# A change to a kernel

A Trainium2 kernel in Tile for eight cores. Each change is traced through the code before it is run; then its result is given, and at the end why.

## The inputs

From the reference program:

~~~python
kernel_name = 'mk_adj_ffn_d2_adj_r2_99be3e'
~~~

The reference program's inputs, by name, type and shape, before any split over the cores:

~~~text
x: bfloat16 [32, 256, 128]
adj: bfloat16 [256, 256]
L0_gnn_bias_in: bfloat16 [256, 128]
L0_gnn_bias_out: bfloat16 [256, 128]
L0_gnn_gate_w_in: bfloat16 [128, 1]
L0_gnn_gate_b_in: bfloat16 [256, 1]
L0_gnn_gate_w_out: bfloat16 [128, 1]
L0_gnn_gate_b_out: bfloat16 [256, 1]
L0_gnn_loop_gate: bfloat16 [128, 1]
L0_ffn_W1: bfloat16 [128, 512]
L0_ffn_b1: bfloat16 [512]
L0_ffn_Wg: bfloat16 [512, 8]
L0_ffn_bg: bfloat16 [8]
L0_ffn_Wd: bfloat16 [8, 512, 128]
L0_ffn_bd: bfloat16 [8, 128]
L1_gnn_Wg0: bfloat16 [128, 128]
L1_gnn_bg0: bfloat16 [128]
L1_gnn_Wg1: bfloat16 [128, 128]
L1_gnn_bg1: bfloat16 [128]
L1_gnn_Wih: bfloat16 [4, 512, 128]
L1_gnn_Whh: bfloat16 [4, 512, 128]
L1_gnn_bih: bfloat16 [4, 512]
L1_gnn_bhh: bfloat16 [4, 512]
L1_ffn_router_w: bfloat16 [8, 128]
L1_ffn_w1: bfloat16 [8, 341, 128]
L1_ffn_w2: bfloat16 [8, 128, 341]
L1_ffn_w3: bfloat16 [8, 341, 128]
~~~

## The kernel

This version passes the check below.

~~~python
import concourse.bass as bass
import concourse.tile as tile
from concourse import mybir
from concourse.masks import make_identity
BF = mybir.dt.bfloat16
F32 = mybir.dt.float32
AF = mybir.ActivationFunctionType
OP = mybir.AluOpType
AX = mybir.AxisListType
NB = 4
BUFS = {"Ym": 2, "sg": 2, "tg": 2, "cn": 2, "v": 2, "tcn": 2, "ht": 2, "xg": 3, "sa": 3, "hm": 3, "a1": 2, "a2": 2}
GROUPS = ((0, 1), (2, 3))
def input_shard_spec():
    return {"x": (("core_a", "core_b", "hbm"), None, None)}
def kernel(tc, ins, outs):
    nc = tc.nc
    x, adj, out = ins["x"], ins["adj"], outs[0]
    from contextlib import ExitStack
    with ExitStack() as es:
        cp = es.enter_context(tc.tile_pool(name="const", bufs=1))
        wks = [es.enter_context(tc.tile_pool(name="work%d" % g, bufs=2)) for g in range(2)]
        sms = [es.enter_context(tc.tile_pool(name="small%d" % g, bufs=2)) for g in range(2)]
        cur = [0]
        class _P:
            def __init__(self, pools):
                self.pools = pools
            def tile(self, shape, dt, name, tag):
                tag = tag or name
                g = cur[0]
                return self.pools[g].tile(
                    shape, dt, name="%s_g%d" % (name, g), tag=tag, bufs=BUFS.get(tag, 1))
        wk, sm = _P(wks), _P(sms)
        pps = [es.enter_context(tc.tile_pool(name="ps%d" % g, bufs=2, space=bass.MemoryType.PSUM)) for g in range(2)]
        pbig = es.enter_context(tc.tile_pool(name="psb", bufs=4, space=bass.MemoryType.PSUM))
        nc.scalar.preload_act_table_set("gelu_and_others")
        def ps(shape, dt=F32):
            return pps[cur[0]].tile(shape, dt, name="ps_g%d" % cur[0], tag="ps")
        def pb(shape, dt=F32):
            return pbig.tile(shape, dt, name="psb_t", tag="psb")
        idf = cp.tile([128, 128], F32, name="idf")
        make_identity(nc, idf[:])
        idb = cp.tile([128, 128], BF, name="idb")
        nc.vector.tensor_copy(idb[:], idf[:])
        mhalf = cp.tile([128, 4], F32, name="mhalf")
        nc.gpsimd.memset(mhalf[:], -0.5)
        gb3 = cp.tile([128, 2, 3], BF, name="gb3")
        nc.gpsimd.memset(gb3[:], 0.0)
        zero = cp.tile([64, 128], BF, name="zero")
        nc.gpsimd.memset(zero[:], 0.0)
        desc = cp.tile([128, 4, 8], F32, name="desc")
        nc.gpsimd.iota(
            desc[:], pattern=[[0, 4], [-1, 8]], base=8, channel_multiplier=0, allow_small_or_imprecise_dtypes=True
        )
        ones_c = cp.tile([128, 1], BF, name="ones_c")
        nc.gpsimd.memset(ones_c[:], 1.0)
        ind = cp.tile([8, 4], BF, name="ind")
        nc.gpsimd.memset(ind[:], 0.0)
        for o in (0, 4):
            nc.gpsimd.affine_select(
                out=ind[:], in_=ind[:], compare_op=OP.not_equal, fill=0.5, base=-o,
                pattern=[[-1, 4]], channel_multiplier=1,
            )
        nc.gpsimd.tensor_scalar(out=ind[:, 2:3], in0=ind[:, 2:3], scalar1=2.0, scalar2=None, op0=OP.mult)
        xs = cp.tile([128, NB, 2, 128], BF, name="xs")
        for g in range(2):
            nc.sync.dma_start(
                out=xs[:, 2 * g : 2 * g + 2], in_=x[2 * g : 2 * g + 2].rearrange("b (p t) d -> p b t d", t=2)
            )
        adjN = cp.tile([128, 2, 256], BF, name="adjN")
        nc.scalar.dma_start(out=adjN[:], in_=adj.rearrange("(t p) s -> p t s", p=128))
        gw3t = cp.tile([128, 3], BF, name="gw3t")
        for j, nm in enumerate(("L0_gnn_gate_w_in", "L0_gnn_gate_w_out", "L0_gnn_loop_gate")):
            nc.scalar.dma_start(out=gw3t[:, j : j + 1], in_=ins[nm][:, :])
        gw3 = gw3t[:]
        for j, nm in enumerate(("L0_gnn_gate_b_in", "L0_gnn_gate_b_out")):
            nc.sync.dma_start(out=gb3[:, :, j], in_=ins[nm].rearrange("(p t) o -> p (t o)", t=2))
        bin_ = cp.tile([128, 2, 128], BF, name="bin_")
        bout = cp.tile([128, 2, 128], BF, name="bout")
        nc.sync.dma_start(out=bin_[:], in_=ins["L0_gnn_bias_in"].rearrange("(p t) d -> p t d", t=2))
        nc.sync.dma_start(out=bout[:], in_=ins["L0_gnn_bias_out"].rearrange("(p t) d -> p t d", t=2))
        rows = cp.tile([16, 128], BF, name="rows")
        nc.sync.dma_start(out=rows[0:4, :], in_=ins["L0_ffn_b1"].rearrange("(g h) -> g h", h=128))
        nc.sync.dma_start(out=rows[4:12, :], in_=ins["L1_ffn_router_w"][:, :])
        W1 = cp.tile([128, 512], BF, name="W1")
        nc.sync.dma_start(out=W1[:], in_=ins["L0_ffn_W1"][:, :])
        Wg = cp.tile([128, 4, 8], BF, name="Wg")
        nc.sync.dma_start(out=Wg[:], in_=ins["L0_ffn_Wg"].rearrange("(k p) e -> p k e", p=128))
        bgB = cp.tile([128, 8], BF, name="bgB")
        nc.sync.dma_start(out=bgB[:], in_=ins["L0_ffn_bg"][:].partition_broadcast(128))
        WihT = cp.tile([128, 4, 4, 128], BF, name="WihT")
        WhhT = cp.tile([128, 4, 4, 128], BF, name="WhhT")
        nc.sync.dma_start_transpose(
            out=WihT[:].rearrange("d p g h -> d (p g h)"), in_=ins["L1_gnn_Wih"].rearrange("p j h -> (p j) h"))
        nc.sync.dma_start_transpose(
            out=WhhT[:, 1:4].rearrange("d p g h -> d (p g h)"),
            in_=ins["L1_gnn_Whh"][1:4].rearrange("p j h -> (p j) h"))
        Wd = cp.tile([128, 4, 8, 128], BF, name="Wd")
        for k in range(4):
            nc.sync.dma_start(
                out=Wd[:, k], in_=ins["L0_ffn_Wd"][:, k * 128 : (k + 1) * 128, :].rearrange("e p c -> p e c")
            )
        bdr = cp.tile([8, 128], BF, name="bdr")
        nc.sync.dma_start(out=bdr[:], in_=ins["L0_ffn_bd"][:, :])
        bg0r = cp.tile([1, 128], BF, name="bg0r")
        nc.sync.dma_start(out=bg0r[:], in_=ins["L1_gnn_bg0"].rearrange("(o h) -> o h", o=1))
        bg1B = cp.tile([128, 128], BF, name="bg1B")
        nc.sync.dma_start(out=bg1B[:], in_=ins["L1_gnn_bg1"][:].partition_broadcast(128))
        G0 = cp.tile([128, 128], BF, name="G0")
        G1 = cp.tile([128, 128], BF, name="G1")
        nc.sync.dma_start(out=G0[:], in_=ins["L1_gnn_Wg0"][:, :])
        nc.sync.dma_start(out=G1[:], in_=ins["L1_gnn_Wg1"][:, :])
        brow = cp.tile([8, 4, 128], BF, name="brow")
        nc.sync.dma_start(out=brow[0:4], in_=ins["L1_gnn_bih"].rearrange("p (g h) -> g p h", h=128))
        nc.sync.dma_start(out=brow[4:8], in_=ins["L1_gnn_bhh"].rearrange("p (g h) -> g p h", h=128))
        w1T = cp.tile([128, 2728], BF, name="w1T")
        w3T = cp.tile([128, 2728], BF, name="w3T")
        wtl = cp.tile([128, 2, 16], BF, name="wtl")
        w2T = cp.tile([128, 3, 1024], BF, name="w2T")
        w2f = ins["L1_ffn_w2"].rearrange("e c h -> (e c) h")
        HOFF = (0, 128, 213)
        for j, (t, nm) in enumerate(((w1T, "L1_ffn_w1"), (w3T, "L1_ffn_w3"))):
            f = ins[nm].rearrange("e h c -> (e h) c")
            nc.sync.dma_start_transpose(out=t[:, 0:2720], in_=f[0:2720, :])
            nc.sync.dma_start_transpose(out=wtl[:, j], in_=f[2712:2728, :])
        for k in range(3):
            nc.sync.dma_start_transpose(out=w2T[:, k], in_=w2f[:, HOFF[k] : HOFF[k] + 128])
        for j, t in enumerate((w1T, w3T)):
            nc.sync.dma_start(out=t[:, 2720:2728], in_=wtl[:, j, 8:16])
        nc.sync.dma_start(
            out=w2T[0:43, 2].rearrange("p (a b) -> p a b", b=128),
            in_=zero[0:43].unsqueeze(1).broadcast_to([43, 8, 128]))
        adjT = cp.tile([128, 2, 256], BF, name="adjT")
        atp = pb([128, 2, 256], BF)
        for mt in range(2):
            for tt in range(2):
                nc.tensor.transpose(atp[:, mt, tt * 128 : (tt + 1) * 128], adjN[:, tt, mt::2], idb[:])
        nc.scalar.copy(adjT[:], atp[:])
        rps = pb([128, 16], BF)
        nc.tensor.transpose(rps[:, 0:12], rows[0:12, :], idb[0:12, 0:12])
        colf = cp.tile([128, 16], F32, name="colf")
        nc.scalar.copy(colf[:, 0:12], rps[:, 0:12])
        b1c = colf[:, 0:4]
        rwT = colf[:, 4:12]
        rsp = pb([1, 256])
        for m in range(2):
            nc.tensor.matmul(rsp[:], lhsT=ones_c[:], rhs=adjT[:, m], start=m == 0, stop=m == 1)
        rsum = cp.tile([1, 2, 256], BF, name="rsum")
        for b in range(2):
            nc.scalar.copy(rsum[:, b], rsp[:])
        x1 = cp.tile([128, NB, 2, 128], F32, name="x1")
        x2 = cp.tile([128, NB, 2, 128], F32, name="x2")
        x3 = cp.tile([128, NB, 2, 128], F32, name="x3")
        def layernorm(src, tag, dt=BF):
            st = sm.tile([128, 4, 6], F32, name="st", tag="st")
            mv = sm.tile([128, 4, 2], F32, name="mv", tag="mv")
            for i in range(4):
                nc.vector.bn_stats(st[:, i], src[:, i])
                nc.vector.bn_aggr(mv[:, i], st[:, i])
            ve = sm.tile([128, 4], F32, name="ve", tag="ve")
            nc.gpsimd.tensor_scalar(out=ve[:], in0=mv[:, :, 1], scalar1=1e-5, scalar2=None, op0=OP.add)
            rs = sm.tile([128, 4], F32, name="rs", tag="rs")
            nc.gpsimd.tensor_tensor(out=rs[:], in0=ve[:], in1=mhalf[:], op=OP.pow)
            xn = wk.tile([128, 4, 128], dt, name="xn" + tag, tag="xn" + tag)
            for i in range(4):
                nc.vector.tensor_scalar(
                    out=xn[:, i], in0=src[:, i], scalar1=mv[:, i, 0:1], scalar2=rs[:, i : i + 1],
                    op0=OP.subtract, op1=OP.mult,
                )
            return xn
        def transpose4(src, tag):
            tp = ps([128, 4, 128], BF)
            for i in range(4):
                nc.tensor.transpose(tp[:, i], src[:, i], idb[:])
            t = wk.tile([128, 4, 128], BF, name="T" + tag, tag="T" + tag)
            nc.vector.tensor_copy(t[:], tp[:])
            return t
        def bc(ap, n):
            return ap.unsqueeze(2).broadcast_to([128, 4, n])
        def first_hot(L, m, tag):
            w = sm.tile([128, 4, 8], F32, name="w" + tag, tag="w" + tag)
            nc.vector.tensor_tensor(out=w[:], in0=L[:], in1=bc(m[:], 8), op=OP.is_equal)
            nc.vector.tensor_tensor(out=w[:], in0=w[:], in1=desc[:], op=OP.mult)
            wm = sm.tile([128, 4], F32, name="wm" + tag, tag="wm" + tag)
            nc.vector.tensor_reduce(out=wm[:], in_=w[:], axis=AX.X, op=OP.max)
            nc.vector.tensor_tensor(out=w[:], in0=w[:], in1=bc(wm[:], 8), op=OP.is_equal)
            return w
        def exps(L, m, tag):
            d = sm.tile([128, 4, 8], F32, name="d" + tag, tag="d" + tag)
            nc.vector.tensor_tensor(out=d[:], in0=L[:], in1=bc(m[:], 8), op=OP.subtract)
            t = sm.tile([128, 4, 8], F32, name="t" + tag, tag="t" + tag)
            nc.scalar.activation(t[:], d[:], AF.Tanh, scale=0.5)
            den = sm.tile([128, 4, 8], F32, name="de" + tag, tag="de" + tag)
            nc.vector.tensor_scalar(out=den[:], in0=t[:], scalar1=-1.0, scalar2=1.0, op0=OP.mult, op1=OP.add)
            nc.vector.reciprocal(den[:], den[:])
            nc.vector.scalar_tensor_tensor(
                out=t[:], in0=t[:], scalar=1.0, in1=den[:], op0=OP.add, op1=OP.mult
            )
            z = sm.tile([128, 4], F32, name="z" + tag, tag="z" + tag)
            nc.vector.reduce_sum(z[:], t[:], axis=AX.X)
            return t, z
        st = [dict() for _ in GROUPS]
        def tok(t, g):
            return t[:, 2 * g : 2 * g + 2].rearrange("p b t d -> p (b t) d")
        def gnn0(g):
            cur[0] = g
            src = tok(xs, g)
            xn = layernorm(src, "a")
            xnT = transpose4(xn, "a")
            gl = ps([128, 4, 3])
            for i in range(4):
                nc.tensor.matmul(gl[:, i], lhsT=xnT[:, i], rhs=gw3, start=True, stop=True)
            s = sm.tile([128, 4, 3], F32, name="s", tag="s")
            nc.vector.tensor_tensor(
                out=s[:].rearrange("p (b t) k -> p b t k", b=2),
                in0=gl[:].rearrange("p (b t) k -> p b t k", b=2),
                in1=gb3[:].unsqueeze(1).broadcast_to([128, 2, 2, 3]), op=OP.add,
            )
            nc.scalar.activation(s[:], s[:], AF.Tanh, scale=0.5)
            nc.vector.tensor_scalar(out=s[:], in0=s[:], scalar1=0.5, scalar2=0.5, op0=OP.mult, op1=OP.add)
            s12 = sm.tile([128, 4], F32, name="s12", tag="s12")
            nc.vector.tensor_tensor(out=s12[:], in0=s[:, :, 0], in1=s[:, :, 1], op=OP.add)
            mp = [pb([128, 2, 128]) for _ in range(2)]
            xnv = xn[:].rearrange("p (b t) d -> p b t d", b=2)
            for nt in range(2):
                for m in range(2):
                    nc.tensor.matmul(
                        mp[nt][:], lhsT=adjT[:, m, nt::2], rhs=xnv[:, :, m],
                        start=m == 0, stop=m == 1,
                    )
            pr = wk.tile([128, 4, 4, 128], BF, name="pr", tag="pr")
            acc = ps([128, 4, 128])
            for i in range(4):
                b, nt = divmod(i, 2)
                nc.vector.tensor_scalar(out=pr[:, i, 0], in0=xn[:, i], scalar1=s[:, i, 2:3], scalar2=None, op0=OP.mult)
                nc.scalar.activation(pr[:, i, 3], mp[nt][:, b], AF.Copy, scale=s12[:, i : i + 1])
                nc.scalar.activation(pr[:, i, 1], bin_[:, nt], AF.Copy, scale=s[:, i, 0:1])
                nc.vector.tensor_scalar(out=pr[:, i, 2], in0=bout[:, nt], scalar1=s[:, i, 1:2], scalar2=None, op0=OP.mult)
                for j in range(4):
                    nc.tensor.matmul(acc[:, i], lhsT=idb[:], rhs=pr[:, i, j], start=j == 0, stop=j == 3)
            nc.vector.scalar_tensor_tensor(
                out=tok(x1, g), in0=acc[:], scalar=0.0, in1=src, op0=OP.max, op1=OP.add)
        def ffn0(g):
            cur[0] = g
            xn = layernorm(tok(x1, g), "b")
            xT = transpose4(xn, "b")
            HT = wk.tile([128, 4, 512], BF, name="HT", tag="HT")
            for k in range(4):
                hp = pb([128, 512])
                nc.tensor.matmul(hp[:], lhsT=W1[:, k * 128 : (k + 1) * 128],
                                 rhs=xT[:].rearrange("p a b -> p (a b)"), start=True, stop=True)
                nc.scalar.activation(HT[:, k], hp[:], AF.Gelu, bias=b1c[:, k : k + 1])
            lp = ps([128, 4, 8])
            for i in range(4):
                for k in range(4):
                    nc.tensor.matmul(lp[:, i], lhsT=HT[:, k, i * 128 : (i + 1) * 128], rhs=Wg[:, k],
                                     start=k == 0, stop=k == 3)
            L = sm.tile([128, 4, 8], F32, name="L0", tag="L0")
            nc.vector.tensor_tensor(out=L[:], in0=lp[:], in1=bgB[:].unsqueeze(1).broadcast_to([128, 4, 8]), op=OP.add)
            m = sm.tile([128, 4], F32, name="m0", tag="m0")
            nc.vector.reduce_max(m[:], L[:], axis=AX.X)
            _, z = exps(L, m, "0")
            nc.vector.reciprocal(z[:], z[:])
            w = first_hot(L, m, "0")
            gt = sm.tile([128, 4, 8], F32, name="gt0", tag="gt0")
            nc.vector.tensor_tensor(out=gt[:], in0=w[:], in1=bc(z[:], 8), op=OP.mult)
            gtT = ps([8, 4, 128])
            for i in range(4):
                nc.tensor.transpose(gtT[:, i], gt[:, i], idf[:])
            gTs = wk.tile([8, 4, 128], BF, name="gTs", tag="gTs")
            nc.scalar.copy(gTs[:], gtT[:])
            accp = ps([128, 4, 128])
            for i in range(4):
                Ym = wk.tile([128, 8, 128], BF, name="Ym", tag="Ym")
                for half in range(2):
                    yp = pb([128, 4, 128])
                    for k in range(4):
                        nc.tensor.matmul(yp[:], lhsT=HT[:, k, i * 128 : (i + 1) * 128],
                                         rhs=Wd[:, k, half * 4 : half * 4 + 4], start=k == 0, stop=k == 3)
                    if half == 0:
                        nc.vector.tensor_tensor(
                            out=Ym[:, 0:4], in0=yp[:],
                            in1=gt[:, i, 0:4].unsqueeze(2).broadcast_to([128, 4, 128]), op=OP.mult)
                    else:
                        for e in range(4):
                            nc.scalar.activation(Ym[:, 4 + e], yp[:, e], AF.Copy, scale=gt[:, i, 4 + e : 5 + e])
                nc.tensor.matmul(accp[:, i], lhsT=gTs[:, i], rhs=bdr[:], start=True, stop=False, skip_group_check=True)
                for e in range(8):
                    nc.tensor.matmul(accp[:, i], lhsT=idb[:], rhs=Ym[:, e], start=False, stop=e == 7,
                                     skip_group_check=True)
            nc.vector.tensor_tensor(out=tok(x2, g), in0=accp[:], in1=tok(x1, g), op=OP.add)
        def gcn(g):
            cur[0] = g
            xn = layernorm(tok(x2, g), "c")
            zp = ps([128, 2, 256])
            for b in range(2):
                for m in range(2):
                    nc.tensor.matmul(zp[:, b], lhsT=xn[:, b * 2 + m], rhs=adjT[:, m], start=m == 0, stop=m == 1)
            zT = wk.tile([128, 512], BF, name="zT", tag="zT")
            nc.vector.tensor_copy(zT[:], zp[:].rearrange("p a b -> p (a b)"))
            hp = ps([128, 512])
            nc.tensor.matmul(hp[:], lhsT=G0[:], rhs=zT[:], start=True, stop=False)
            nc.tensor.matmul(hp[:], lhsT=bg0r[:], rhs=rsum[:].rearrange("p a b -> p (a b)"), start=False, stop=True)
            h1 = wk.tile([128, 512], BF, name="h1", tag="h1")
            nc.scalar.activation(h1[:], hp[:], AF.Relu)
            h1v = h1[:].rearrange("p (b t) -> p b t", b=2)
            up = ps([128, 4, 128])
            for i in range(4):
                nc.tensor.matmul(up[:, i], lhsT=h1v[:, i // 2, i % 2 :: 2], rhs=G1[:], start=True, stop=True)
            u = wk.tile([128, 4, 128], BF, name="u", tag="u")
            nc.vector.tensor_tensor(out=u[:], in0=up[:], in1=bg1B[:].unsqueeze(1).broadcast_to([128, 4, 128]), op=OP.add)
            h2p = ps([128, 2, 256])
            for b in range(2):
                for m in range(2):
                    nc.tensor.matmul(h2p[:, b], lhsT=u[:, b * 2 + m], rhs=adjT[:, m], start=m == 0, stop=m == 1)
            hh = wk.tile([128, 2, 256], BF, name="hh", tag="hh")
            nc.scalar.activation(hh[:], h2p[:], AF.Relu)
            st[g]["h"] = hh
        def halve_weights():
            for t, p0 in ((WihT, 0), (WhhT, 1)):
                nc.vector.tensor_scalar(out=t[:, p0:, 0:2], in0=t[:, p0:, 0:2], scalar1=0.5, scalar2=None, op0=OP.mult)
                nc.vector.tensor_scalar(out=t[:, p0:, 3], in0=t[:, p0:, 3], scalar1=0.5, scalar2=None, op0=OP.mult)
        def half_up(t):
            nc.vector.tensor_scalar(out=t, in0=t, scalar1=0.5, scalar2=0.5, op0=OP.mult, op1=OP.add)
        def lstm(g):
            cur[0] = g
            hin = st[g]["h"]
            h2 = cp.tile([128, 2, 256], BF, name="h2_%d" % g)
            for p in range(1, 5):
                nw = 256 // p
                n = 2 * nw
                C = None
                hs = None
                for s in range(p):
                    src = (hin if p == 1 else h2)[:, :, s : s + (nw - 1) * p + 1 : p]
                    fl = s > 0
                    sg = wk.tile([128, 4, 2, nw], BF, name="sg", tag="sg")
                    if p == 1:
                        banks = ((0,), (2,), (3,))
                    elif p == 4:
                        banks = ((0, 1, 2, 3),)
                    else:
                        banks = ((0, 1), (2, 3)) if fl else ((0,), (2, 3))
                    for gates in banks:
                        g0, ng = gates[0], len(gates)
                        zp = ps([128, ng, 2, nw])
                        nc.tensor.matmul(
                            zp[:].rearrange("p g b w -> p g (b w)"), lhsT=brow[:, p - 1],
                            rhs=ind[:, g0 : g0 + ng].unsqueeze(2).broadcast_to([8, ng, n]),
                            start=True, stop=False, skip_group_check=True)
                        for j, gate in enumerate(gates):
                            nc.tensor.matmul(zp[:, j], lhsT=WihT[:, p - 1, gate], rhs=src, start=False, stop=not fl,
                                             skip_group_check=True)
                        if fl:
                            for j, gate in enumerate(gates):
                                nc.tensor.matmul(zp[:, j], lhsT=WhhT[:, p - 1, gate], rhs=hs, start=False, stop=True,
                                                 skip_group_check=True)
                        nc.scalar.activation(sg[:, g0 : g0 + ng], zp[:], AF.Tanh)
                    half_up(sg[:, 0:2] if fl else sg[:, 0])
                    cn = wk.tile([128, 2, nw], BF, name="cn", tag="cn")
                    if fl:
                        v = wk.tile([128, 2, nw], BF, name="v", tag="v")
                        nc.vector.tensor_tensor(out=v[:], in0=sg[:, 1], in1=C[:], op=OP.mult)
                    nc.vector.tensor_tensor(out=cn[:], in0=sg[:, 0], in1=sg[:, 2], op=OP.mult)
                    if fl:
                        nc.vector.tensor_tensor(out=cn[:], in0=v[:], in1=cn[:], op=OP.add)
                    C = cn
                    tcn = wk.tile([128, 2, nw], BF, name="tcn", tag="tcn")
                    nc.scalar.activation(tcn[:], C[:], AF.Tanh)
                    half_up(sg[:, 3])
                    if s == p - 1:
                        dst = h2[:, :, p - 1 : p - 1 + (nw - 1) * p + 1 : p]
                    else:
                        ht = wk.tile([128, 2, nw], BF, name="ht", tag="ht")
                        dst = ht[:]
                        hs = dst
                    nc.vector.tensor_tensor(out=dst, in0=sg[:, 3], in1=tcn[:], op=OP.mult)
            hT = ps([128, 4, 128], BF)
            for i in range(4):
                nc.tensor.transpose(hT[:, i], h2[:, i // 2, i % 2 :: 2], idb[:])
            nc.vector.tensor_tensor(out=tok(x3, g), in0=hT[:], in1=tok(x2, g), op=OP.add)
        osb = cp.tile([128, NB, 2, 128], BF, name="osb")
        def router(g):
            cur[0] = g
            xn = layernorm(tok(x3, g), "d", F32)
            tp = ps([128, 4, 128])
            for i in range(4):
                nc.tensor.transpose(tp[:, i], xn[:, i], idf[:])
            xT32 = wk.tile([128, 4, 128], F32, name="xT32", tag="xT32")
            nc.vector.tensor_copy(xT32[:], tp[:])
            xT = wk.tile([128, 512], BF, name="xTm", tag="xTm")
            nc.scalar.copy(xT[:], tp[:].rearrange("p a b -> p (a b)"))
            lp = ps([128, 4, 8])
            for i in range(4):
                nc.tensor.matmul(lp[:, i], lhsT=xT32[:, i], rhs=rwT, start=True, stop=True)
            L = sm.tile([128, 4, 8], F32, name="L1", tag="L1")
            nc.vector.tensor_copy(L[:], lp[:])
            m = sm.tile([128, 4], F32, name="m1", tag="m1")
            nc.vector.reduce_max(m[:], L[:], axis=AX.X)
            E, z = exps(L, m, "1")
            o1 = first_hot(L, m, "1")
            L2 = sm.tile([128, 4, 8], F32, name="L2", tag="L2")
            nc.vector.scalar_tensor_tensor(out=L2[:], in0=o1[:], scalar=-3.0e38, in1=L[:], op0=OP.mult, op1=OP.add)
            m2 = sm.tile([128, 4], F32, name="m2", tag="m2")
            nc.vector.reduce_max(m2[:], L2[:], axis=AX.X)
            o2 = first_hot(L2, m2, "2")
            nc.vector.tensor_tensor(out=o2[:], in0=o2[:], in1=E[:], op=OP.mult)
            e2 = sm.tile([128, 4], F32, name="e2", tag="e2")
            nc.vector.reduce_sum(e2[:], o2[:], axis=AX.X)
            nc.vector.scalar_tensor_tensor(out=z[:], in0=z[:], scalar=1e-9, in1=e2[:], op0=OP.mult, op1=OP.add)
            nc.vector.tensor_scalar(out=z[:], in0=z[:], scalar1=1.0, scalar2=None, op0=OP.add)
            nc.vector.reciprocal(z[:], z[:])
            gt = sm.tile([128, 4, 8], F32, name="gt1", tag="gt1")
            nc.vector.tensor_tensor(out=gt[:], in0=o1[:], in1=o2[:], op=OP.add)
            nc.vector.tensor_tensor(out=gt[:], in0=gt[:], in1=bc(z[:], 8), op=OP.mult)
            gtT = ps([8, 4, 128])
            for i in range(4):
                nc.tensor.transpose(gtT[:, i], gt[:, i], idf[:])
            gTs = wk.tile([8, 512], BF, name="gTm", tag="gTm")
            nc.scalar.copy(gTs[:], gtT[:].rearrange("p a b -> p (a b)"))
            gB = wk.tile([128, 8, 512], BF, name="gB", tag="gB")
            for e in range(8):
                nc.sync.dma_start(out=gB[:, e], in_=gTs[e : e + 1, :].unsqueeze(1).broadcast_to([1, 128, 512]))
            st[g]["xT"], st[g]["gB"] = xT, gB
        def moe(g):
            cur[0] = g
            xT, gB = st[g]["xT"], st[g]["gB"]
            acc = ps([128, 512])
            steps = [(e, k) for e in range(8) for k in range(3)]
            p1s, hms, xgs = {}, {}, {}
            def issue_p1(j):
                e, k = steps[j]
                p1 = pb([128, 512])
                o = e * 341 + HOFF[k]
                nc.tensor.matmul(p1[:], lhsT=w1T[:, o : o + 128], rhs=xT[:], start=True, stop=True)
                a = wk.tile([128, 512], BF, name="sa", tag="sa")
                nc.scalar.activation(a[:], p1[:], AF.Silu)
                p1s[j] = a
            def issue_w2(j):
                e, k = steps[j]
                nc.tensor.matmul(acc[:], lhsT=w2T[:, k, e * 128 : (e + 1) * 128], rhs=hms[j][:],
                                 start=j == 0, stop=j == len(steps) - 1, skip_group_check=True)
            def issue_xg(e):
                xg = wk.tile([128, 512], BF, name="xg", tag="xg")
                eng = nc.vector if e % 2 == 0 else nc.gpsimd
                eng.tensor_tensor(out=xg[:], in0=gB[:, e], in1=xT[:], op=OP.mult)
                xgs[e] = xg
            issue_p1(0)
            issue_xg(0)
            issue_xg(1)
            for j, (e, k) in enumerate(steps):
                if j + 1 < len(steps):
                    issue_p1(j + 1)
                p3 = pb([128, 512])
                o = e * 341 + HOFF[k]
                nc.tensor.matmul(p3[:], lhsT=w3T[:, o : o + 128], rhs=xgs[e][:], start=True, stop=True)
                hm = wk.tile([128, 512], BF, name="hm", tag="hm")
                nc.vector.tensor_tensor(out=hm[:], in0=p3[:], in1=p1s[j][:], op=OP.mult)
                hms[j] = hm
                if k == 2 and e + 2 < 8:
                    issue_xg(e + 2)
                if j > 0:
                    issue_w2(j - 1)
            issue_w2(len(steps) - 1)
            yT = wk.tile([128, 512], F32, name="yT", tag="yT")
            nc.scalar.copy(yT[:], acc[:])
            yp = ps([128, 4, 128])
            for i in range(4):
                nc.tensor.transpose(yp[:, i], yT[:, i * 128 : (i + 1) * 128], idf[:])
            nc.vector.tensor_tensor(out=tok(osb, g), in0=yp[:], in1=tok(x3, g), op=OP.add)
        every = cp.tile([128, 2, 8, 512], BF, name="every")
        def finish(g):
            with tc.collective(replica_groups=[list(range(8))], shared_outs=[every[:, g]], sems=1) as cc:
                (recv,) = cc.sems
                cc.remote_dma_broadcast_einops(
                    every[:, g], osb[:, 2 * g : 2 * g + 2].rearrange("p b t d -> p (b t d)"), remote_sem=recv,
                    repeat="R p f -> S p R f")
                cc.wait_inc(recv, 16, acquire=[every[:, g]])
            ov = out.rearrange("(r q b) (p t) d -> p q r b (t d)", r=8, q=2, t=2)
            for r in range(8):
                (nc.sync if r % 2 == 0 else nc.scalar).dma_start(
                    out=ov[:, g, r], in_=every[:, g, r].rearrange("p (b f) -> p b f", b=2))
        gnn0(0)
        gnn0(1)
        ffn0(0)
        gcn(0)
        halve_weights()
        lstm(0)
        ffn0(1)
        gcn(1)
        lstm(1)
        router(0)
        moe(0)
        finish(0)
        router(1)
        moe(1)
        finish(1)
~~~

## The check

Each version is built for the chip and then run in the instruction-level simulator with its race detector on. The run must end, and the outputs must be finite and agree with the reference within bounds. A version can fail by a data race, a semaphore race, a deadlock, NaN or inf, wrong values, a read of memory that it has not written, or a refusal by the build. The simulator fills memory that was never written with NaN and refuses most reads of bytes that still belong to an earlier tile. Tile gives a tile its slot at its first write; tiles of one tag take their slots in the order in which the code first writes them, while other ready work may be reordered; a deadlock over slots is found when the kernel is built.

## Change 1, to the kernel above

~~~diff
--- before.py
+++ after.py
@@ -53,13 +53,15 @@
         )
         ones_c = cp.tile([128, 1], BF, name="ones_c")
         nc.gpsimd.memset(ones_c[:], 1.0)
-        ind = cp.tile([8, 4], BF, name="ind")
+        ind = cp.tile([128, 4], BF, name="ind")
         nc.gpsimd.memset(ind[:], 0.0)
         for o in (0, 4):
             nc.gpsimd.affine_select(
                 out=ind[:], in_=ind[:], compare_op=OP.not_equal, fill=0.5, base=-o,
                 pattern=[[-1, 4]], channel_multiplier=1,
             )
+        brow = cp.tile([128, 4, 128], BF, name="brow")
+        nc.gpsimd.memset(brow[:], 0.0)
         nc.gpsimd.tensor_scalar(out=ind[:, 2:3], in0=ind[:, 2:3], scalar1=2.0, scalar2=None, op0=OP.mult)
         xs = cp.tile([128, NB, 2, 128], BF, name="xs")
         for g in range(2):
@@ -109,7 +111,6 @@
         G1 = cp.tile([128, 128], BF, name="G1")
         nc.sync.dma_start(out=G0[:], in_=ins["L1_gnn_Wg0"][:, :])
         nc.sync.dma_start(out=G1[:], in_=ins["L1_gnn_Wg1"][:, :])
-        brow = cp.tile([8, 4, 128], BF, name="brow")
         nc.sync.dma_start(out=brow[0:4], in_=ins["L1_gnn_bih"].rearrange("p (g h) -> g p h", h=128))
         nc.sync.dma_start(out=brow[4:8], in_=ins["L1_gnn_bhh"].rearrange("p (g h) -> g p h", h=128))
         w1T = cp.tile([128, 2728], BF, name="w1T")
@@ -156,10 +157,8 @@
             for i in range(4):
                 nc.vector.bn_stats(st[:, i], src[:, i])
                 nc.vector.bn_aggr(mv[:, i], st[:, i])
-            ve = sm.tile([128, 4], F32, name="ve", tag="ve")
-            nc.gpsimd.tensor_scalar(out=ve[:], in0=mv[:, :, 1], scalar1=1e-5, scalar2=None, op0=OP.add)
             rs = sm.tile([128, 4], F32, name="rs", tag="rs")
-            nc.gpsimd.tensor_tensor(out=rs[:], in0=ve[:], in1=mhalf[:], op=OP.pow)
+            nc.gpsimd.scalar_tensor_tensor(out=rs[:], in0=mv[:, :, 1], scalar=1e-5, in1=mhalf[:], op0=OP.add, op1=OP.pow)
             xn = wk.tile([128, 4, 128], dt, name="xn" + tag, tag="xn" + tag)
             for i in range(4):
                 nc.vector.tensor_scalar(
@@ -245,7 +244,7 @@
             xT = transpose4(xn, "b")
             HT = wk.tile([128, 4, 512], BF, name="HT", tag="HT")
             for k in range(4):
-                hp = pb([128, 512])
+                hp = ps([128, 512])
                 nc.tensor.matmul(hp[:], lhsT=W1[:, k * 128 : (k + 1) * 128],
                                  rhs=xT[:].rearrange("p a b -> p (a b)"), start=True, stop=True)
                 nc.scalar.activation(HT[:, k], hp[:], AF.Gelu, bias=b1c[:, k : k + 1])
@@ -345,7 +344,7 @@
                         zp = ps([128, ng, 2, nw])
                         nc.tensor.matmul(
                             zp[:].rearrange("p g b w -> p g (b w)"), lhsT=brow[:, p - 1],
-                            rhs=ind[:, g0 : g0 + ng].unsqueeze(2).broadcast_to([8, ng, n]),
+                            rhs=ind[:, g0 : g0 + ng].unsqueeze(2).broadcast_to([128, ng, n]),
                             start=True, stop=False, skip_group_check=True)
                         for j, gate in enumerate(gates):
                             nc.tensor.matmul(zp[:, j], lhsT=WihT[:, p - 1, gate], rhs=src, start=False, stop=not fl,
@@ -424,7 +423,7 @@
         def moe(g):
             cur[0] = g
             xT, gB = st[g]["xT"], st[g]["gB"]
-            acc = ps([128, 512])
+            acc = ps([128, 4, 128])
             steps = [(e, k) for e in range(8) for k in range(3)]
             p1s, hms, xgs = {}, {}, {}
             def issue_p1(j):
@@ -437,8 +436,10 @@
                 p1s[j] = a
             def issue_w2(j):
                 e, k = steps[j]
-                nc.tensor.matmul(acc[:], lhsT=w2T[:, k, e * 128 : (e + 1) * 128], rhs=hms[j][:],
-                                 start=j == 0, stop=j == len(steps) - 1, skip_group_check=True)
+                for i in range(4):
+                    nc.tensor.matmul(acc[:, i], lhsT=hms[j][:, i * 128 : (i + 1) * 128],
+                                     rhs=w2T[:, k, e * 128 : (e + 1) * 128],
+                                     start=j == 0, stop=j == len(steps) - 1, skip_group_check=True)
             def issue_xg(e):
                 xg = wk.tile([128, 512], BF, name="xg", tag="xg")
                 eng = nc.vector if e % 2 == 0 else nc.gpsimd
@@ -461,12 +462,7 @@
                 if j > 0:
                     issue_w2(j - 1)
             issue_w2(len(steps) - 1)
-            yT = wk.tile([128, 512], F32, name="yT", tag="yT")
-            nc.scalar.copy(yT[:], acc[:])
-            yp = ps([128, 4, 128])
-            for i in range(4):
-                nc.tensor.transpose(yp[:, i], yT[:, i * 128 : (i + 1) * 128], idf[:])
-            nc.vector.tensor_tensor(out=tok(osb, g), in0=yp[:], in1=tok(x3, g), op=OP.add)
+            nc.vector.tensor_tensor(out=tok(osb, g), in0=acc[:], in1=tok(x3, g), op=OP.add)
         every = cp.tile([128, 2, 8, 512], BF, name="every")
         def finish(g):
             with tc.collective(replica_groups=[list(range(8))], shared_outs=[every[:, g]], sems=1) as cc:
@@ -489,8 +485,8 @@
         gcn(1)
         lstm(1)
         router(0)
+        router(1)
         moe(0)
         finish(0)
-        router(1)
         moe(1)
         finish(1)
~~~

### Trace

1. The diff, hunk by hunk.
   - `ind` grows from [8, 4] to [128, 4]. `brow` becomes [128, 4, 128], moves up, and gets `nc.gpsimd.memset(brow[:], 0.0)`.
   - The old `brow` allocation is removed; its two DMAs stay.
   - `layernorm`: tile `ve` and two gpsimd instructions become one `nc.gpsimd.scalar_tensor_tensor` writing `rs`.
   - `ffn0`: `hp` moves from tag `psb` (4 banks, shared) to tag `ps` (2 banks per group).
   - `lstm`: the rhs broadcast becomes `[128, ng, n]`.
   - `moe`: `acc` becomes [128, 4, 128]. `issue_w2` swaps operands and issues four matmuls per step.
   - `moe` tail: `yT`, the copy, the `yp` transposes are removed; the add reads `acc`.
   - `router(1)` moves ahead of `moe(0)`.

2. `ind` and `brow`. Do rows 8 to 127 add anything to the bias matmul? The memset zeroes `ind` over 128 partitions. The select value is p - j - o, and fill 0.5 lands where it is zero: p = j for o = 0 (rows 0 to 3), p = j + 4 for o = 4 (rows 4 to 7). Later rows stay 0. `brow` rows 8 to 127 are 0 from the memset, and the DMAs fill 0:4 and 4:8 afterwards. The DMAs overlap the memset, and Tile tracks that write-after-write. The contraction over 128 rows gives the same sum as over 8, and no row is unwritten. The doubling of column 2 still covers all rows. Both lhsT [128, 128] and rhs [128, ng, n] have 128 partitions. This closes.

3. `layernorm`. The new instruction computes (mv + 1e-5) pow -0.5: op0 add with the scalar, then op1 pow with `mhalf`. The old pair computed the same. `mv[:, :, 1]` is [128, 4] with step 2, `mhalf` is [128, 4], and `rs` is [128, 4] F32, all in SBUF, so the ban on GpSimd touching PSUM does not apply. `mv` is written by four `bn_aggr` calls on VectorE first. Whether this instruction form is accepted on GpSimd is not stated by the Trainium skill; the two ALU operations themselves are those already run there. A small residual doubt about the build remains.

4. `hp` in `ffn0`. Can tag `ps` run out of slots? Each pool has two. Order in one `ffn0`: tp, hp0, hp1, hp2, hp3, lp, gtT, accp. tp is released after the copy to `T`. Each hp is read by one Gelu and released: hp2 waits for hp0's Gelu, hp3 for hp1's. None needs a later tile of the tag. `lp` takes a slot after hp2 and its accumulation reads `HT` and `Wg`. `accp` stays open while `yp` uses `psb`, so nothing else asks for `ps` meanwhile. Bank size: 512 fp32 is one 2 KiB bank. No cycle.

5. Moved `router(1)`. It uses pools of group 1: `work1` (`xTm`, `gTm`, `gB` among others), `small1` and `ps1`. `moe(0)` reads `st[0]["xT"]` and `st[0]["gB"]`, from `work0`. `x3` of group 1 is written by `lstm(1)` earlier. During `moe(0)`, its `acc` holds a `ps0` slot and nothing else asks `ps0`. No slot or name crosses groups in the `work`, `small` and `ps` pools. This closes. PSUM stays 2 + 2 + 4 = 8 banks.

6. Swapped operands in `issue_w2`. lhsT = `hms[j][:, i*128:(i+1)*128]`: 128 hidden rows, 128 tokens. rhs = `w2T[:, k, e*128:(e+1)*128]`: 128 hidden rows, 128 channels. The output is [tokens, channels], as `tok(osb, g)` needs, with i indexing (b t) just as `tp[:, i]` did when `xT` was made. So removing the transposes keeps the layout. The final add takes one PSUM input (`acc`) and one SBUF input. The `hm` ring of 3 is read by `issue_w2(j - 1)` after hm j is written, so at most two are live. The shapes close.

7. Start flags in `issue_w2`. `acc` is [128, 4, 128] F32, exactly 2 KiB per partition, so all four slices share one bank. Each output covers 128 partitions, so all four quadrants. The flag is `start=j == 0` for each i. Does one slice's start disturb another slice whose sum is still open? The Trainium skill's PSUM page says a first matmul clears the written bits of the whole bank on the quadrants touched, leaving data; a later matmul without the flag overwrites where the bit is clear.
   - j = 0, i = 0: bank cleared; columns 0-127 written, bits set.
   - j = 0, i = 1: bank cleared, so bits 0-127 drop; columns 128-255 set.
   - j = 0, i = 2: bits 128-255 drop; columns 256-383 set.
   - j = 0, i = 3: bits 256-383 drop; columns 384-511 set.
   - j = 1, i = 0: no start, bits clear, so step 1's product overwrites step 0's. Same for i = 1 and 2. For i = 3 the bit is set, so it adds.
   - j = 2 (middle steps alike): all bits set, all add.
   - j = 23: adds, then the result is read.
   Slices 0, 1, 2 therefore hold the sum over steps 1 to 23; slice 3 holds 0 to 23.

8. Do the other slice-wise groups in one bank suffer the same? In `gnn0`, `for j in range(4)` sits inside the i loop, so a slice is complete before the next start. `accp` in `ffn0` runs its bias and eight e terms per i likewise. `lstm` uses one start over the whole `zp`. In `moe` alone the i loop is inside the j loop, so four groups are open together. `skip_group_check=True` leaves the group check off for these, so a refusal from it is not expected.

9. Size of the loss. Step 0 is e = 0, k = 0: hidden units 0 to 127 of 341 of expert 0, from `HOFF[0]` = 0. With k = 2 starting at 213 and its first 43 rows of w2 zeroed, nothing else supplies those units. Every token of slices 0, 1 and 2 whose top two include expert 0 loses roughly a third of that expert's hidden units. Tokens not routed there have gate 0 in `gB[:, 0]`, so they lose nothing. About a quarter of tokens would be hit if routing is even. The values stay finite: the overwritten data are ordinary products. The residual `x3` dilutes the error, so tolerance is the one way to escape.

10. Weighing. The bias widening, slot moves and reordering close. The GpSimd three-operand form is a slight build doubt. The bank-wide clearing in `issue_w2` is certain on every schedule, since TensorE matmuls land in program order and the simulator follows the written bits. It raises no error by itself. The forecast is finite outputs that disagree with the reference through the lost step-0 term in three of four slices of both groups.

Verdict before the run: it gives wrong values (chance of passing: 7 in 100).

### Result

The version was refused by the build.

~~~text
ValueError: I-239: Engine Pool is invalid for TensorScalarPtr instruction. Must be DVE. A scalar_tensor_tensor runs only on the Vector engine (DVE), and the compiler refuses the program. Use nc.vector.scalar_tensor_tensor
~~~

## Trying a fix

Step 3 left the form open: I-239 refuses `layernorm`'s `nc.gpsimd.scalar_tensor_tensor` on Pool. `pow` must stay in a form already accepted there, so `rs` is filled in place, without `ve`. Step 7's bank clearing sits behind the refusal; `issue_w2` needs one start, at j = 0, i = 0.

~~~diff
--- before.py
+++ after.py
@@ -159,5 +159,6 @@
                 nc.vector.bn_aggr(mv[:, i], st[:, i])
             rs = sm.tile([128, 4], F32, name="rs", tag="rs")
-            nc.gpsimd.scalar_tensor_tensor(out=rs[:], in0=mv[:, :, 1], scalar=1e-5, in1=mhalf[:], op0=OP.add, op1=OP.pow)
+            nc.gpsimd.tensor_scalar(out=rs[:], in0=mv[:, :, 1], scalar1=1e-5, scalar2=None, op0=OP.add)
+            nc.gpsimd.tensor_tensor(out=rs[:], in0=rs[:], in1=mhalf[:], op=OP.pow)
             xn = wk.tile([128, 4, 128], dt, name="xn" + tag, tag="xn" + tag)
             for i in range(4):
@@ -440,5 +441,5 @@
                     nc.tensor.matmul(acc[:, i], lhsT=hms[j][:, i * 128 : (i + 1) * 128],
                                      rhs=w2T[:, k, e * 128 : (e + 1) * 128],
-                                     start=j == 0, stop=j == len(steps) - 1, skip_group_check=True)
+                                     start=j == 0 and i == 0, stop=j == len(steps) - 1, skip_group_check=True)
             def issue_xg(e):
                 xg = wk.tile([128, 512], BF, name="xg", tag="xg")
~~~

Both Pool forms already pass in the base kernel, and the in-place `pow` reads only its own elements, so the refusal should go. In `moe`, the first matmul clears the bank's bits; slices 1 to 3 find them clear and overwrite, and steps 1 to 23 add in all four slices. Space shrinks by `ve`. What remains is a fault in the wider bias matmul or the moved `router(1)` that the refusal hid, which the trace makes unlikely. Chance of passing: 89 in 100.

The patched version passed the check.

The run confirms that the build accepts the patched kernel and the check passes; it was not run on a chip. The patch removes the refused call and the extra starts, but gives up the fused `layernorm` instruction. The start hunk was not tested alone. The message names `nc.vector.scalar_tensor_tensor`, untried here with `pow`. "Space shrinks by `ve`" is false of the patch, since the failing version already had no `ve`.

## Why change 1 failed

The rule comes from the message: a `scalar_tensor_tensor` runs only on the Vector engine, whatever its ALU operations. Before the change, separate Pool `tensor_scalar` and `tensor_tensor` calls kept `layernorm` within it.

The second rule is the PSUM page's: a start clears the written bits of the whole bank on the quadrants touched. The single-output matmul into `acc` had kept one group there; four slices open at once in one bank cannot each have a start of their own.

On a chip. The build refuses this version, so no program exists and nothing reaches a chip.

The trace in hindsight. Step 3 went wrong in its weighing. It left acceptance of the form open, then leaned on "the two ALU operations themselves are those already run there", which says nothing about the instruction that carries them. Step 10 kept it as "a slight build doubt" and ranked it below a fault that only a completed build can show. The printed code gave a hint: every other `scalar_tensor_tensor` stands on `nc.vector`, while the compute calls printed for Pool are `tensor_scalar`, `tensor_tensor`, `memset`, `iota` and `affine_select`. That is a pattern, not proof; the message settles it.

Steps 7 and 8 rest on the PSUM page's bank-wide clear. The wrong values that they predict were never run: the refusal came first, and the patched version mends both places at once. Step 9's "About a quarter of tokens" assumes even routing and counts the tokens of all four slices; only three slices are damaged, so it is nearer three sixteenths of all tokens.

To carry over. When separate GpSimd instructions are fused into a `scalar_tensor_tensor`, check that the engine accepts that instruction, not only its ALU operations; the message here allows it on the Vector engine alone.
